# A change to a kernel

A Trainium2 kernel in Tile for eight cores. Each change is traced through the code before it is run; then its result is given, and at the end why.

## The inputs

From the reference program:

~~~python
kernel_name = 'mk_adaln_d1_jaxref_r4_bf691c'
~~~

The reference program's inputs, by name, type and shape, before any split over the cores:

~~~text
L0_attn_x: bfloat16 [8, 1024, 256]
L0_attn_ln_w: bfloat16 [256]
L0_attn_ln_b: bfloat16 [256]
L0_attn_in_proj_w: bfloat16 [256, 1312]
L0_attn_conv_w: bfloat16 [768, 4]
L0_attn_conv_b: bfloat16 [768]
L0_attn_dt_bias: bfloat16 [32]
L0_attn_A_log: bfloat16 [32]
L0_attn_D_skip: bfloat16 [32]
L0_attn_rms_w: bfloat16 [512]
L0_attn_out_proj_w: bfloat16 [512, 256]
L0_attn_mlp_w1: bfloat16 [256, 1024]
L0_attn_mlp_b1: bfloat16 [1024]
L0_attn_mlp_w2: bfloat16 [1024, 256]
L0_attn_mlp_b2: bfloat16 [256]
L0_ffn_w1_w: bfloat16 [1024, 256]
L0_ffn_w1_s: bfloat16 [1024]
L0_ffn_w2_w: bfloat16 [1024, 256]
L0_ffn_w2_s: bfloat16 [1024]
L0_ffn_h1_w: bfloat16 [1024, 1024]
L0_ffn_h1_s: bfloat16 [1024]
L0_ffn_h2_w: bfloat16 [1024, 1024]
L0_ffn_h2_s: bfloat16 [1024]
L0_ffn_w3_w: bfloat16 [256, 1024]
L0_ffn_w3_s: bfloat16 [256]
L0_c: bfloat16 [8, 256]
L0_wmod: bfloat16 [256, 1536]
~~~

## The kernel

This version passes the check below.

~~~python
import numpy as np
import ml_dtypes
from concourse import mybir
BF = mybir.dt.bfloat16
F32 = mybir.dt.float32
ACT = mybir.ActivationFunctionType
OP = mybir.AluOpType
G8 = [list(range(8))]
ALL = ("core_a", "core_b", "hbm")
BLK = (1, 2, 2, 2, 1)
NB = len(BLK)
TI = tuple(sum(BLK[:b]) for b in range(NB))
def input_shard_spec():
    return {
        "L0_attn_x": (ALL, None, None),
        "L0_c": (ALL, None),
        "L0_ffn_w1_w": (ALL, None),
        "L0_ffn_w2_w": (ALL, None),
        "L0_ffn_h1_w": (ALL, None),
        "L0_ffn_h2_w": (ALL, None),
        "L0_ffn_w3_w": (ALL, None),
    }
def _consts():
    k = np.arange(128)
    kk, ii = k[:, None], k[None, :]
    half = (kk // 64) == (ii // 64)
    ident = kk == ii
    tri64 = (kk <= ii) & half
    after = kk > ii
    ones = np.ones((128, 128), bool)
    first = np.broadcast_to(kk < 64, (128, 128))
    after1 = (kk > ii) & (kk < 64)
    ind = np.repeat(kk % 8 == np.arange(8)[None, :], 128, axis=1)
    gm = (kk % 64) <= np.arange(64)[None, :]
    c16 = np.concatenate([np.asarray(a, np.float32) for a in
                          (ident, tri64, after, ones, first, after1, ind, gm)], axis=1)
    s = (k // 8) % 4
    negb = -(s % 2).astype(np.float32)
    mv = (s < 2).astype(np.float32)
    c32 = np.stack([negb, mv, 1 - mv, mv - 1, mv], axis=1).astype(np.float32)
    return c16.astype(ml_dtypes.bfloat16), c32
def kernel(tc, ins, outs):
    nc = tc.nc
    out = outs[0]
    x_d = ins["L0_attn_x"]
    cst = tc.alloc_tile_pool(name="cst", bufs=1)
    wk = tc.alloc_tile_pool(name="wk", bufs=2)
    wk1 = tc.alloc_tile_pool(name="wk1", bufs=1)
    pd = tc.alloc_tile_pool(name="pd", bufs=2, space=_psum())
    pf = tc.alloc_tile_pool(name="pf", bufs=3, space=_psum())
    ps = tc.alloc_tile_pool(name="ps", bufs=3, space=_psum())
    def T(shape, dt, name, tag=None):
        return cst.tile(shape, dt, name=name, tag=tag or name)
    def bc(ap, axis, n):
        a = ap.unsqueeze(axis)
        shp = list(a.shape)
        shp[axis] = n
        return a.to_broadcast(shp)
    xs = T([128, 8, 256], BF, "xs")
    xv = x_d[0].rearrange("(i p) d -> p i d", p=128)
    nc.sync.dma_start(xs[:, 0:1, :], xv[:, 0:1, :])
    crow = T([128, 2], BF, "crow")
    nc.scalar.dma_start(crow[:], ins["L0_c"][:, :].rearrange("o (k p) -> p (o k)", p=128))
    wmod = T([128, 2, 1536], BF, "wmod", "x1")
    wmv = ins["L0_wmod"][:, :].rearrange("(k p) n -> p k n", p=128)
    nc.sync.dma_start(wmod[:, :, 0:512], wmv[:, :, 0:512])
    c16n, c32n = _consts()
    c16_d = nc.inline_tensor(c16n, name="c16_const")
    c32_d = nc.inline_tensor(c32n, name="c32_const")
    c16 = T([128, 1856], BF, "c16")
    c32 = T([128, 5], F32, "c32")
    nc.scalar.dma_start(c16[:, 0:768], c16_d[:, 0:768])
    ident = c16[:, 0:128]
    tri64, after, ones, first, after1 = (c16[:, 128 * j:128 * j + 128] for j in range(1, 6))
    ind = c16[:, 768:1792].rearrange("p (h i) -> p h i", h=8)
    gm = c16[:, 1792:1856]
    R_LW, R_LB, R_CB, R_RMS, R_B1, R_S1, R_S2, R_H1, R_H2, R_S3, R_B2 = 0, 2, 4, 10, 14, 22, 30, 38, 46, 54, 56
    nrow = 58
    rows = T([64, 128], BF, "rows")
    def rowload(eng, key, r0, n):
        eng.dma_start(rows[r0:r0 + n, :], ins[key][:].rearrange("(r c) -> r c", c=128))
    def rowb(key, n, name, eng):
        t = T([128, n], BF, name)
        eng.dma_start(t[:], ins[key][:].unsqueeze(0).to_broadcast([128, n]))
        return t
    w_in = T([128, 2, 1312], BF, "w_in")
    w_iv = ins["L0_attn_in_proj_w"][:, :].rearrange("(k p) n -> p k n", p=128)
    nc.sync.dma_start(w_in[:, :, 512:1312], w_iv[:, :, 512:1312])
    rowload(nc.gpsimd, "L0_attn_ln_w", R_LW, 2)
    rowload(nc.gpsimd, "L0_attn_ln_b", R_LB, 2)
    rowload(nc.gpsimd, "L0_attn_conv_b", R_CB, 6)
    dtb = rowb("L0_attn_dt_bias", 32, "dtb", nc.gpsimd)
    alog = rowb("L0_attn_A_log", 32, "alog", nc.gpsimd)
    cwr = T([6, 128, 4], BF, "cwr")
    nc.sync.dma_start(cwr[:], ins["L0_attn_conv_w"][:, :].rearrange("(r c) k -> r c k", c=128))
    nat = T([128, 2, 1024], BF, "nat", "x2")
    nat1 = wk1.tile([128, 2, 256], BF, name="nat1", tag="g2")
    nat3 = wk1.tile([32, 1024], BF, name="nat3", tag="hg")
    nc.sync.dma_start(nat1[:, 0, :], ins["L0_ffn_w1_w"][:, :])
    nc.sync.dma_start(nat1[:, 1, :], ins["L0_ffn_w2_w"][:, :])
    nc.sync.dma_start(nat[:, 0, :], ins["L0_ffn_h1_w"][:, :])
    nc.sync.dma_start(nat[:, 1, :], ins["L0_ffn_h2_w"][:, :])
    nc.sync.dma_start(nat3[:], ins["L0_ffn_w3_w"][:, :])
    nc.sync.dma_start(xs[:, 1:3, :], xv[:, 1:3, :])
    nc.sync.dma_start(c16[:, 768:1856], c16_d[:, 768:1856])
    nc.sync.dma_start(c32[:], c32_d[:, :])
    nc.sync.dma_start(w_in[:, :, 0:512], w_iv[:, :, 0:512])
    dsk = T([4, 8], BF, "dsk")
    nc.sync.dma_start(dsk[:], ins["L0_attn_D_skip"][:].rearrange("(r c) -> r c", c=8))
    rowload(nc.sync, "L0_attn_rms_w", R_RMS, 4)
    for key, r0 in (("L0_attn_mlp_b1", R_B1), ("L0_ffn_w1_s", R_S1),
                    ("L0_ffn_w2_s", R_S2), ("L0_ffn_h1_s", R_H1), ("L0_ffn_h2_s", R_H2)):
        rowload(nc.sync, key, r0, 8)
    rowload(nc.sync, "L0_ffn_w3_s", R_S3, 2)
    rowload(nc.sync, "L0_attn_mlp_b2", R_B2, 2)
    nc.sync.dma_start(wmod[:, :, 512:1536], wmv[:, :, 512:1536])
    wo = T([128, 4, 256], BF, "wo")
    nc.sync.dma_start(wo[:], ins["L0_attn_out_proj_w"][:, :].rearrange("(k p) n -> p k n", p=128))
    m1 = T([128, 2, 1024], BF, "m1")
    nc.sync.dma_start(m1[:], ins["L0_attn_mlp_w1"][:, :].rearrange("(k p) n -> p k n", p=128))
    m2 = T([128, 8, 256], BF, "m2")
    nc.sync.dma_start(m2[:], ins["L0_attn_mlp_w2"][:, :].rearrange("(k p) n -> p k n", p=128))
    nc.sync.dma_start(xs[:, 3:8, :], xv[:, 3:8, :])
    cols = T([128, 64], F32, "cols")
    kcol = T([128, 32], F32, "kcol")
    modb = T([128, 3, 256], BF, "modb")
    gw = T([128, 256], F32, "gw")
    gab2 = T([128, 256], BF, "gab2")
    mcol = T([128, 8], F32, "mcol")
    hres = T([128, 8, 256], BF, "hres")
    xn1 = T([128, 8, 256], BF, "xn1")
    XT = T([128, 2, 1024], BF, "XT")
    dtv = T([128, 8, 32], F32, "dtv")
    dah = T([128, 8, 4, 4, 8], BF, "dah")
    dal = T([128, 8, 4, 4, 8], BF, "dal")
    S = T([128, 512], BF, "S")
    dD = T([128, 4, 128], BF, "dD")
    dC = T([128, 6, 4, 128], BF, "dC")
    Ar = T([128, 32], F32, "Ar")
    cT = T([128, 2], BF, "cT")
    cB = T([128, 2, 128], BF, "cB")
    xpad = []
    for i in range(2):
        t = T([128, 16, 96], BF, f"xpad{i}")
        nc.vector.memset(t[:], 0.0)
        xpad.append(t)
    nh = T([128, 2], F32, "nh")
    nc.vector.memset(nh[:], -0.5)
    def rstd_of(mv, n, name):
        r = wk.tile([128, 2], F32, name=name + "r")
        v = wk.tile([128, 2], F32, name=name + "v")
        nc.gpsimd.tensor_scalar(v[:, 0:n], mv, 1e-5, None, op0=OP.add)
        nc.gpsimd.tensor_tensor(r[:, 0:n], v[:, 0:n], nh[:, 0:n], op=OP.pow)
        return r
    def ln_stats(src, n, name):
        st = wk.tile([128, 2, 6], F32, name=name + "st")
        mv = wk.tile([128, 2, 2], F32, name=name + "mv")
        for i in range(n):
            nc.vector.bn_stats(st[:, i, :], src[:, i, :])
            nc.vector.bn_aggr(mv[:, i, :], st[:, i, :])
        return mv, rstd_of(mv[:, 0:n, 1], n, name)
    def ln_apply(dst, src, n, stats):
        mv, r = stats
        for i in range(n):
            nc.vector.tensor_scalar(dst[:, i, :], src[:, i, :], mv[:, i, 0:1], r[:, i:i + 1],
                                    op0=OP.subtract, op1=OP.mult)
    def layernorm(dst, src, n, name):
        ln_apply(dst, src, n, ln_stats(src, n, name))
    def to_channels(dst, src, n, scale, bias, act=False):
        for k in range(2):
            tp = ps.tile([128, 2, 128], BF, name="tp", tag="sm")
            for i in range(n):
                nc.tensor.transpose(tp[:, i, :], src[:, i, 128 * k:128 * k + 128], ident)
            tv = tp[:, 0:n, :].rearrange("p a b -> p (a b)")
            if act:
                nc.scalar.activation(dst(k), tv, ACT.Identity, scale=scale(k), bias=bias(k))
            else:
                nc.vector.tensor_scalar(dst(k), tv, scale(k), bias(k), op0=OP.mult, op1=OP.add)
    def tap(m, k):
        return kcol[:, 8 + 6 * k + m:9 + 6 * k + m]
    def lnw(k):
        return cols[:, R_LW + k:R_LW + k + 1]
    def lnb(k):
        return cols[:, R_LB + k:R_LB + k + 1]
    def mod_rows(j):
        mp = pf.tile([128, 2, 256], F32, name="mp", tag="ff")
        for kt in range(2):
            nc.tensor.matmul(mp[:].rearrange("p a b -> p (a b)"), lhsT=cB[:, kt, :],
                             rhs=wmod[:, kt, 512 * j:512 * j + 512], start=kt == 0, stop=kt == 1)
        return mp
    def prep0():
        nc.scalar.activation(cT[:], crow[:], ACT.Silu)
        nc.vector.tensor_copy(cB[:], bc(cT[:], 2, 128))
        return mod_rows(0)
    def prep1():
        rps = ps.tile([128, 64], BF, name="rps", tag="sm")
        nc.tensor.transpose(rps[:, 0:10], rows[0:10, :], ident[0:10, 0:10])
        nc.vector.tensor_copy(cols[:, 0:10], rps[:, 0:10])
        kps = ps.tile([128, 64], BF, name="kps", tag="sm")
        for k in range(4):
            nc.tensor.transpose(kps[:, 8 + 6 * k:14 + 6 * k], cwr[:, :, k], ident[0:6, 0:6])
        nc.vector.tensor_copy(kcol[:, 8:32], kps[:, 8:32])
    def taps(ms, put):
        for m in ms:
            for k in range(4):
                put(dC[:, m, k, :], ident, tap(m, k))
    def on_act(o, i, sc):
        nc.scalar.activation(o, i, ACT.Copy, scale=sc)
    def on_dve(o, i, sc):
        nc.vector.tensor_scalar(o, i, sc, None, op0=OP.mult)
    def on_pool(o, i, sc):
        nc.gpsimd.tensor_scalar(o, i, sc, None, op0=OP.mult)
    def prep2():
        rps = ps.tile([128, 64], BF, name="rps", tag="sm")
        nc.tensor.transpose(rps[:, 0:nrow], rows[0:nrow, :], ident[0:nrow, 0:nrow])
        nc.scalar.copy(cols[:, 10:nrow], rps[:, 10:nrow])
        dsk16 = T([4, 8, 16], BF, "dsk16")
        nc.gpsimd.tensor_copy(dsk16[:], bc(dsk[:], 2, 16))
        kps = ps.tile([128, 64], BF, name="kps", tag="sm")
        nc.tensor.transpose(kps[:, 0:4], dsk16[:].rearrange("p a b -> p (a b)"), ident[0:4, 0:4])
        nc.scalar.copy(kcol[:, 0:4], kps[:, 0:4])
        for t in range(4):
            on_act(dD[:, t, :], ident, kcol[:, t:t + 1])
    def prep3():
        mc = ps.tile([128, 4, 2], F32, name="mc", tag="sm")
        for j in range(8):
            for kt in range(2):
                nc.tensor.matmul(mc[:, j // 2, j % 2:j % 2 + 1], lhsT=wmod[:, kt, 512 + 128 * j:640 + 128 * j],
                                 rhs=cT[:, kt:kt + 1], start=kt == 0, stop=kt == 1)
        ms4 = T([128, 4, 2], F32, "ms4")
        nc.vector.tensor_copy(ms4[:], mc[:])
        nc.vector.tensor_copy(mcol[:, 0:4:2], ms4[:, 1, :])
        nc.vector.tensor_scalar(mcol[:, 4:8:2], ms4[:, 2, :], 1.0, None, op0=OP.add)
        ga, gb = ms4[:, 0:4:3, :], T([128, 2, 2], F32, "gates")
        mg = T([128, 2, 2], F32, "mg")
        nc.vector.tensor_scalar(mg[:], ga, -1.0, 0.25, op0=OP.mult, op1=OP.max)
        nc.vector.tensor_tensor(mg[:], mg[:], ga, op=OP.max)
        sg = T([128, 2, 2], F32, "sg")
        nc.vector.tensor_scalar(sg[:], ga, 0.0, 2.0, op0=OP.is_ge, op1=OP.mult)
        nc.vector.scalar_tensor_tensor(gb[:], sg[:], -1.0, mg[:], op0=OP.add, op1=OP.mult)
        gv = T([128, 4, 2], F32, "gv")
        gh = T([128, 2], BF, "gh")
        nc.vector.tensor_copy(gv[:, 0, :], gb[:, 0, :])
        nc.vector.tensor_tensor(gv[:, 1, :], gb[:, 0, :], cols[:, R_B2:R_B2 + 2], op=OP.mult)
        nc.vector.tensor_tensor(gv[:, 2, :], gb[:, 1, :], cols[:, R_S3:R_S3 + 2], op=OP.mult)
        nc.vector.tensor_copy(gh[:], gv[:, 2, :])
        nc.vector.tensor_tensor(gv[:, 3, :], gv[:, 2, :], gh[:], op=OP.subtract)
        yield
        dg = wk1.tile([128, 4, 2, 128], BF, name="dg", tag="a")
        for v in range(4):
            for k in range(2):
                on_act(dg[:, v, k, :], ident, gv[:, v, k:k + 1])
        br = pf.tile([128, 2, 256], F32, name="br", tag="ff")
        bw = pf.tile([128, 256], F32, name="bw", tag="ff")
        for v in range(2):
            nc.tensor.matmul(br[:, v, :], lhsT=ones, rhs=dg[:, v, :, :].rearrange("p a b -> p (a b)"), start=True, stop=True)
        for v in range(2, 4):
            nc.tensor.matmul(bw[:], lhsT=ones, rhs=dg[:, v, :, :].rearrange("p a b -> p (a b)"), start=v == 2, stop=v == 3)
        nc.scalar.copy(modb[:, 2, :], br[:, 0, :])
        nc.scalar.copy(gab2[:], br[:, 1, :])
        nc.scalar.copy(gw[:], bw[:])
        yield
    mineA = wk1.tile([128, 2, 2, 128], BF, name="mineA", tag="a")
    mineB = T([128, 2, 8, 128], BF, "mineB", "x3")
    mineC = T([128, 8, 32], BF, "mineC")
    gA = T([128, 8, 512], BF, "gA")
    gB1 = T([128, 8, 1024], BF, "gB1")
    gB2 = T([128, 8, 1024], BF, "gB2")
    gC = T([128, 8, 256], BF, "gC")
    def gather(*pairs):
        with tc.collective(replica_groups=G8, shared_outs=[d[:] for d, _ in pairs], sems=len(pairs)) as cc:
            for (dst, src), recv in zip(pairs, cc.sems):
                cc.remote_dma_broadcast_einops(dst[:], src, remote_sem=recv, repeat="R p f -> S p R f")
            for (dst, src), recv in zip(pairs, cc.sems):
                cc.wait_inc(recv, 16, acquire=[dst[:]])
    def weights():
        ta = pf.tile([128, 4, 128], BF, name="ta", tag="ff")
        for w in range(2):
            for k in range(2):
                nc.tensor.transpose(ta[:, 2 * w + k, :], nat1[:, w, 128 * k:128 * k + 128], ident)
        nc.scalar.copy(mineA[:].rearrange("p a b c -> p (a b) c"), ta[:])
        yield
        for w in range(2):
            tb = pf.tile([128, 8, 128], BF, name="tb", tag="ff")
            for k in range(8):
                nc.tensor.transpose(tb[:, k, :], nat[:, w, 128 * k:128 * k + 128], ident)
            nc.scalar.copy(mineB[:, w, :, :], tb[:])
            yield
        tcp = pf.tile([128, 8, 32], BF, name="tcp", tag="ff")
        for k in range(8):
            nc.tensor.transpose(tcp[:, k, :], nat3[:, 128 * k:128 * k + 128], ident[0:32, 0:32])
        nc.scalar.copy(mineC[:], tcp[:])
        gather((gA, mineA[:].rearrange("p a b c -> p (a b c)")),
               (gB1, mineB[:, 0, :, :].rearrange("p b c -> p (b c)")),
               (gB2, mineB[:, 1, :, :].rearrange("p b c -> p (b c)")),
               (gC, mineC[:].rearrange("p b c -> p (b c)")))
    def A1(mt, kt):
        return gA[:, mt, 128 * kt:128 * kt + 128]
    def A2(mt, kt):
        return gA[:, mt, 256 + 128 * kt:256 + 128 * kt + 128]
    w3r = gC[:].rearrange("p r (k o) -> p k r o", k=8)
    EX = [dict() for _ in range(NB)]
    def norms(b):
        n, i0 = BLK[b], TI[b]
        hn = wk.tile([128, 2, 256], BF, name="hn")
        st = ln_stats(xs[:, i0:i0 + n, :], n, "la")
        yield
        ln_apply(hn, xs[:, i0:i0 + n, :], n, st)
        mp = EX[b].pop("mp", None)
        if mp is not None:
            nc.vector.scalar_tensor_tensor(hn[:, 0, :], mp[:, 1, :], 1.0, hn[:, 0, :], op0=OP.add, op1=OP.mult)
            nc.vector.tensor_tensor(hres[:, 0, :], hn[:, 0, :], mp[:, 0, :], op=OP.add)
        else:
            nc.vector.tensor_tensor(hn[:, 0:n], hn[:, 0:n], bc(modb[:, 1, :], 1, n), op=OP.mult)
            nc.vector.tensor_tensor(hres[:, i0:i0 + n, :], hn[:, 0:n], bc(modb[:, 0, :], 1, n), op=OP.add)
        hm = wk.tile([128, 2, 256], BF, name="hm")
        st = ln_stats(hres[:, i0:i0 + n, :], n, "lb")
        yield
        ln_apply(hm, hres[:, i0:i0 + n, :], n, st)
        if 0 < b < 4:
            yield
        to_channels(lambda k: XT[:, k, 128 * i0:128 * (i0 + n)], hm, n, lnw, lnb, act=b in (2, 3))
        if 0 < b < 4:
            yield
        dps = ps.tile([128, 2, 32], F32, name="dps", tag="sm")
        for i in range(n):
            for k in range(2):
                nc.tensor.matmul(dps[:, i, :], lhsT=XT[:, k, 128 * (i0 + i):128 * (i0 + i) + 128],
                                 rhs=w_in[:, k, 1280:1312], start=k == 0, stop=k == 1)
        nc.vector.tensor_tensor(dtv[:, i0:i0 + n, :], dps[:, 0:n], bc(dtb[:], 1, n), op=OP.add)
        yield
    def softplus(i0, i1):
        nc.scalar.activation(dtv[:, i0:i1, :], dtv[:, i0:i1, :], ACT.Softplus)
    def decay(b):
        n, i0 = BLK[b], TI[b]
        i1 = i0 + n
        ve = nc.vector
        da = wk1.tile([128, 2, 32], F32, name="da")
        ve.tensor_tensor(da[:, 0:n], dtv[:, i0:i1, :], bc(Ar[:], 1, n), op=OP.mult)
        ve.tensor_scalar(da[:, 0:n], da[:, 0:n], -87.0, None, op0=OP.max)
        for i in range(n):
            dav = bc(da[:, i, :].rearrange("p (r q) -> p r q", q=8), 2, 4)
            ve.tensor_copy(dah[:, i0 + i], dav)
            ve.tensor_tensor(dal[:, i0 + i], dav, dah[:, i0 + i], op=OP.subtract)
    def pre(b):
        n, i0 = BLK[b], TI[b]
        cs = ps.tile([128, 2, 128], F32, name="cs", tag="sm")
        for i in range(n):
            nc.tensor.matmul(cs[:, i, :], lhsT=dah[:, i0 + i].rearrange("p r s q -> p (r s q)"), rhs=tri64,
                             start=True, stop=False)
            nc.tensor.matmul(cs[:, i, :], lhsT=dal[:, i0 + i].rearrange("p r s q -> p (r s q)"), rhs=tri64,
                             start=False, stop=True)
        chi = wk1.tile([128, 2, 128], BF, name="chi")
        nc.vector.tensor_copy(chi[:, 0:n], cs[:, 0:n])
        W = wk1.tile([128, 2, 128], BF, name="W")
        nc.vector.scalar_tensor_tensor(W[:, 0:n], chi[:, 0:n], c32[:, 0:1], cs[:, 0:n], op0=OP.mult, op1=OP.add)
        LT = wk.tile([128, 2, 128], BF, name="LT")
        nc.vector.tensor_scalar(LT[:, 0:n], W[:, 0:n], c32[:, 3:4], c32[:, 4:5], op0=OP.mult, op1=OP.add)
        V = wk1.tile([128, 2, 128], BF, name="V")
        nc.vector.tensor_scalar(V[:, 0:n], W[:, 0:n], c32[:, 1:2], c32[:, 2:3], op0=OP.mult, op1=OP.add)
        Rr = []
        for i in range(n):
            R = wk.tile([128, 8, 128], BF, name="Rr")
            nc.vector.tensor_tensor(R[:], bc(V[:, i, :], 1, 8), ind, op=OP.mult)
            Rr.append(R)
        EX[b].update(LT=LT, Rr=Rr)
    def exps(b):
        n, i0 = BLK[b], TI[b]
        e = EX[b]
        LT = e["LT"]
        cu = ps.tile([128, 2, 5, 32], F32, name="cu", tag="sm")
        for j, lw in enumerate((tri64, after, ones, first, after1)):
            for src, st in ((dah, True), (dal, False)):
                nc.tensor.matmul(cu[:, 0:n, j, :].rearrange("p n (r q) -> p n r q", q=8), lhsT=lw,
                                 rhs=src[:, i0:i0 + n, :, 0, :], start=st, stop=not st)
        ed = wk.tile([128, 2, 5, 32], F32, name="ed")
        nc.scalar.activation(ed[:, 0:n].rearrange("p n a b -> p (n a b)"),
                             cu[:, 0:n].rearrange("p n a b -> p (n a b)"), ACT.Exp)
        e["ed"] = ed
        e["MT"] = [[] for _ in range(n)]
        yield
        for i in range(n):
            for r in range(0, 4, 2):
                MT = wk.tile([128, 16, 64], BF, name="MT", bufs=4)
                df = [pd.tile([128, 512], F32, name=f"df{rr}", tag="diff") for rr in range(2)]
                for rr in range(2):
                    q0 = 32 * (r + rr)
                    for jh in range(2):
                        nc.tensor.matmul(
                            df[rr][64 * jh:64 * jh + 64, :], lhsT=LT[q0:q0 + 32, i, 64 * jh:64 * jh + 64],
                            rhs=e["Rr"][i][q0:q0 + 32, :, 64 * jh:64 * jh + 64],
                            start=True, stop=True, tile_position=(q0, 64 * jh))
                for rr in range(2):
                    nc.scalar.activation(MT[:, 8 * rr:8 * rr + 8, :].rearrange("p h i -> p (h i)"), df[rr][:], ACT.Exp)
                e["MT"][i].append(MT)
                yield
    def inproj(b):
        n, i0 = BLK[b], TI[b]
        tb = 128 * n
        xpre = wk.tile([128, 6, 4 + 256], BF, name="xpre")
        if b == 0:
            nc.vector.memset(xpre[:, :, 0:4], 0.0)
        else:
            pt = 128 * BLK[b - 1]
            nc.gpsimd.tensor_copy(xpre[:, :, 0:4], EX[b - 1]["xpre"][:, :, pt:pt + 4])
        EX[b]["xpre"] = xpre
        for m in (4, 0, 2):
            mmp = pf.tile([128, 2, 256], F32, name="mmp", tag="ff")
            for j in range(2):
                for k in range(2):
                    nc.tensor.matmul(mmp[:, j, 0:tb], lhsT=w_in[:, k, 512 + 128 * (m + j):640 + 128 * (m + j)],
                                     rhs=XT[:, k, 128 * i0:128 * i0 + tb], start=k == 0, stop=k == 1)
            nc.scalar.copy(xpre[:, m:m + 2, 4:4 + tb], mmp[:, :, 0:tb])
            yield
    def conv(b):
        n, i0 = BLK[b], TI[b]
        tb = 128 * n
        e = EX[b]
        xpre = e["xpre"]
        xc = wk.tile([128, 6, 256], BF, name="xc")
        zs = wk.tile([128, 4, 256], BF, name="zs")
        e["xc"], e["zs"] = xc, zs
        for m in (4, 0, 2):
            cp = pd.tile([128, 2, 256], F32, name="cp", tag="diff")
            for j in range(2):
                for k in range(4):
                    nc.tensor.matmul(cp[:, j, 0:tb], lhsT=dC[:, m + j, k, :], rhs=xpre[:, m + j, 1 + k:1 + k + tb],
                                     start=k == 0, stop=k == 3)
            for j in range(2):
                nc.scalar.activation(xc[:, m + j, 0:tb], cp[:, j, 0:tb], ACT.Silu,
                                     bias=cols[:, R_CB + m + j:R_CB + m + j + 1])
            yield
        for m in range(0, 4, 2):
            mmp = pd.tile([128, 2, 256], F32, name="cp", tag="diff")
            for j in range(2):
                for k in range(2):
                    nc.tensor.matmul(mmp[:, j, 0:tb], lhsT=w_in[:, k, 128 * (m + j):128 + 128 * (m + j)],
                                     rhs=XT[:, k, 128 * i0:128 * i0 + tb], start=k == 0, stop=k == 1)
            nc.scalar.activation(zs[:, m:m + 2, 0:tb], mmp[:, :, 0:tb], ACT.Silu)
            yield
    def scan_a(b, i):
        e = EX[b]
        xc = e["xc"]
        if True:
            c = TI[b] + i
            t0 = 128 * i
            hs = [slice(t0, t0 + 64), slice(t0 + 64, t0 + 128)]
            xp = ps.tile([128, 5, 128], BF, name="xp", tag="sm")
            for t in range(4):
                nc.tensor.transpose(xp[:, t, :], xc[:, t, t0:t0 + 128], ident)
            nc.tensor.transpose(xp[:, 4, :], xc[:, 4, t0:t0 + 128], ident)
            xq = xpad[c % 2]
            xqw = xq[:].rearrange("p h (a e) -> p h a e", a=2)[:, :, :, 0:16]
            nc.vector.tensor_tensor(xqw, xp[:, 0:4, :].rearrange("p t (h a e) -> p (t h) a e", a=2, e=16),
                                    bc(dtv[:, c, :].rearrange("p (h a) -> p h a", a=2), 3, 16), op=OP.mult)
            Bt = wk.tile([128, 128], BF, name="Bt")
            nc.vector.tensor_copy(Bt[:], xp[:, 4, :])
            gp = ps.tile([128, 128], F32, name="gp", tag="sm")
            for jh in range(2):
                nc.tensor.matmul(gp[64 * jh:64 * jh + 64, 0:64], lhsT=xc[:, 4, hs[jh]], rhs=xc[:, 5, hs[jh]],
                                 start=True, stop=True, tile_position=(0, 64 * jh), skip_group_check=True)
            nc.tensor.matmul(gp[0:64, 64:128], lhsT=xc[:, 4, hs[0]], rhs=xc[:, 5, hs[1]],
                             start=True, stop=True, tile_position=(0, 0), skip_group_check=True)
            GT = wk.tile([128, 64], BF, name="GT")
            nc.vector.tensor_tensor(GT[:], gp[:, 0:64], gm, op=OP.mult)
            GO = wk.tile([64, 64], BF, name="GO")
            nc.vector.tensor_copy(GO[:], gp[0:64, 64:128])
            e["ch", i] = dict(xq=xq, xqw=xqw, Bt=Bt, GT=GT, GO=GO)
    def scan_x(b, i):
        e = EX[b]
        ed = e["ed"]
        h = e["ch", i]
        xqw = h["xqw"]
        if True:
            c = TI[b] + i
            def edh(j, p=128):
                return bc(ed[0:p, i, j, :].rearrange("p (h a) -> p h a", a=2), 3, 16)
            xd = None
            if c < 7:
                xd = wk.tile([128, 16, 2, 16], BF, name="xd")
                nc.gpsimd.tensor_tensor(xd[:], xqw, edh(1), op=OP.mult)
            xv = wk.tile([64, 16, 2, 16], BF, name="xv")
            nc.gpsimd.tensor_tensor(xv[:], xqw[0:64], edh(4, 64), op=OP.mult)
            h.update(xd=xd, xv=xv)
    def scan_s(b, i):
        e = EX[b]
        ed = e["ed"]
        if True:
            c = TI[b] + i
            S1 = Sd = None
            if c > 0:
                S1 = wk.tile([128, 512], BF, name="S1")
                nc.gpsimd.tensor_tensor(S1[:].rearrange("p (h e) -> p h e", e=16),
                                        S[:].rearrange("p (h e) -> p h e", e=16), bc(ed[:, i, 3, :], 2, 16), op=OP.mult)
            if 0 < c < 7:
                Sd = wk.tile([128, 32, 16], F32, name="Sd", bufs=1)
                nc.gpsimd.tensor_tensor(Sd[:], S[:].rearrange("p (h e) -> p h e", e=16),
                                        bc(ed[:, i, 2, :], 2, 16), op=OP.mult)
            e["st", i] = (S1, Sd)
    def scan_m(b, i):
        GT = EX[b]["ch", i]["GT"]
        for MT in EX[b]["MT"][i]:
            nc.vector.tensor_scalar(MT[:], MT[:], 1.0, None, op0=OP.min)
        for MT in EX[b]["MT"][i]:
            nc.vector.tensor_tensor(MT[:], MT[:], bc(GT[:], 1, 16), op=OP.mult)
    def scan_b(b, i):
        e = EX[b]
        xc, ed = e["xc"], e["ed"]
        h = e["ch", i]
        S1, Sd = e["st", i]
        xd, xv, Bt, GO = h["xd"], h["xv"], h["Bt"], h["GO"]
        if True:
            c = TI[b] + i
            t0 = 128 * i
            hs = [slice(t0, t0 + 64), slice(t0 + 64, t0 + 128)]
            yop = ps.tile([128, 512], F32, name="yop", tag="sm")
            lo_p = 0 if c > 0 else 64
            if c > 0:
                nc.tensor.matmul(yop[0:64, :], lhsT=xc[:, 5, hs[0]], rhs=S[:], start=True, stop=True,
                                 tile_position=(0, 0))
                nc.tensor.matmul(yop[64:128, :], lhsT=xc[:, 5, hs[1]], rhs=S1[:], start=True, stop=False,
                                 tile_position=(0, 64))
            nc.tensor.matmul(yop[64:128, :], lhsT=GO[:], rhs=xv[:].rearrange("p h a e -> p (h a e)"),
                             start=c == 0, stop=True, tile_position=(0, 64))
            yo = wk.tile([128, 32, 16], BF, name="yo")
            if c == 0:
                nc.gpsimd.memset(yo[0:64], 0.0)
            nc.vector.tensor_tensor(yo[lo_p:128], yop[lo_p:128].rearrange("p (h e) -> p h e", e=16),
                                    bc(ed[lo_p:128, i, 0, :], 2, 16), op=OP.mult)
            if c < 7:
                sp = ps.tile([128, 512], F32, name="sp", tag="sm")
                nc.tensor.matmul(sp[:], lhsT=Bt[:], rhs=xd[:].rearrange("p h a e -> p (h a e)"), start=True, stop=True)
                if c == 0:
                    nc.vector.tensor_copy(S[:], sp[:])
                else:
                    nc.vector.tensor_tensor(S[:], Sd[:].rearrange("p h e -> p (h e)"), sp[:], op=OP.add)
            h["yo"] = yo
    def gated_a(b, i):
        e = EX[b]
        xc, zs = e["xc"], e["zs"]
        if True:
            t0 = 128 * i
            h = e["ch", i]
            xq, MTs, yo = h["xq"], e["MT"][i], h["yo"]
            yps = [ps.tile([128, 4, 64], F32, name=f"yp{jh}", tag="sm") for jh in range(2)]
            for t in range(4):
                for par in range(2):
                    for s in range(4):
                        pr = 4 * t + s
                        hd = 2 * pr + par
                        for jh in range(2):
                            q0 = 64 * jh
                            nc.tensor.matmul(yps[jh][32 * s:32 * s + 32, t, :],
                                             lhsT=xq[q0:q0 + 64, pr, 32 * par:32 * par + 32],
                                             rhs=MTs[hd // 16][q0:q0 + 64, hd % 16, :],
                                             start=(t == 0 and par == 0), stop=False,
                                             skip_group_check=True, tile_position=(q0, 32 * s))
            yg = wk.tile([128, 4, 128], BF, name="yg")
            for jh in range(2):
                sl = slice(t0 + 64 * jh, t0 + 64 * jh + 64)
                for t in range(4):
                    nc.tensor.matmul(yps[jh][:, t, :], lhsT=dD[:, t, :], rhs=xc[:, t, sl], start=False,
                                     stop=False, skip_group_check=True)
                for t in range(4):
                    nc.tensor.matmul(yps[jh][:, t, :], lhsT=yo[:, 8 * t:8 * t + 8, :].rearrange("p h e -> p (h e)"),
                                     rhs=ident[:, 64 * jh:64 * jh + 64], start=False, stop=t == 3,
                                     skip_group_check=True)
                nc.vector.tensor_tensor(yg[:, :, 64 * jh:64 * jh + 64], yps[jh][:], zs[:, :, sl], op=OP.mult)
            y2 = wk.tile([128, 4, 128], BF, name="y2")
            nc.gpsimd.tensor_tensor(y2[:], yg[:], yg[:], op=OP.mult)
            h["yg"], h["y2"] = yg, y2
    def gated_b(b, i):
        e = EX[b]
        h = e["ch", i]
        yg, y2 = h["yg"], h["y2"]
        if i == 0:
            e["o2"] = wk.tile([128, 2, 256], BF, name="o2")
        o2 = e["o2"]
        if True:
            c = TI[b] + i
            op_ = ps.tile([128, 257], F32, name="op_", tag="sm")
            for t in range(4):
                nc.tensor.matmul(op_[:, 0:256], lhsT=yg[:, t, :], rhs=wo[:, t, :], start=t == 0, stop=t == 3)
            for t in range(4):
                nc.tensor.matmul(op_[:, 256:257], lhsT=y2[:, t, :], rhs=ones[:, 0:1], start=t == 0, stop=t == 3)
            ms = wk.tile([128, 1], F32, name="ms")
            nc.vector.tensor_scalar(ms[:], op_[:, 256:257], 1.0 / 512, None, op0=OP.mult)
            rs = rstd_of(ms[:], 1, "rs")
            nc.vector.scalar_tensor_tensor(o2[:, i, :], op_[:, 0:256], rs[:, 0:1], hres[:, c, :],
                                           op0=OP.mult, op1=OP.add)
    def norm2(b):
        n, i0 = BLK[b], TI[b]
        e = EX[b]
        h2 = wk.tile([128, 2, 256], BF, name="h2", tag="hn")
        layernorm(h2, e["o2"], n, "lc")
        e["h2"] = h2
    def tr2(b):
        n = BLK[b]
        i0 = TI[b]
        h2T = wk.tile([128, 2, 256], BF, name="h2T")
        to_channels(lambda k: h2T[:, k, 0:128 * n], EX[b]["h2"], n, lnw, lnb, act=b == 0)
        EX[b]["h2T"] = h2T
    def mlp1(b):
        tb = 128 * BLK[b]
        e = EX[b]
        h2T = e["h2T"]
        a = wk1.tile([128, 8, 256], BF, name="a")
        e["a"] = a
        for m in range(0, 8, 2):
            if b > 1 and m % 4 == 0:
                mmp = pd.tile([128, 2, 256], F32, name="cp", tag="diff")
            else:
                mmp = pf.tile([128, 2, 256], F32, name="mmp", tag="ff")
            for j in range(2):
                for k in range(2):
                    nc.tensor.matmul(mmp[:, j, 0:tb], lhsT=m1[:, k, 128 * (m + j):128 + 128 * (m + j)],
                                     rhs=h2T[:, k, 0:tb], start=k == 0, stop=k == 1)
            for j in range(2):
                nc.scalar.activation(a[:, m + j, 0:tb], mmp[:, j, 0:tb], ACT.Relu,
                                     bias=cols[:, R_B1 + m + j:R_B1 + m + j + 1])
            yield
    def base(b):
        n, i0 = BLK[b], TI[b]
        EX[b]["xb"] = xb = wk.tile([128, 2, 256], BF, name="xb")
        nc.gpsimd.tensor_tensor(xb[:, 0:n], xs[:, i0:i0 + n, :], bc(gab2[:], 1, n), op=OP.add)
    def mlp2(b):
        n, i0 = BLK[b], TI[b]
        e = EX[b]
        o2, a = e["o2"], e["a"]
        xb = e["xb"]
        for i in range(n):
            c = i0 + i
            mo = pf.tile([128, 256], F32, name="mo", tag="ff")
            for k in range(8):
                nc.tensor.matmul(mo[:], lhsT=a[:, k, 128 * i:128 * i + 128], rhs=m2[:, k, :],
                                 start=k == 0, stop=k == 7)
            at = wk.tile([128, 256], BF, name="at")
            nc.vector.tensor_tensor(at[:], mo[:], o2[:, i, :], op=OP.add)
            nc.vector.tensor_tensor(at[:], at[:], modb[:, 2, :], op=OP.mult)
            nc.vector.tensor_tensor(xn1[:, c, :], at[:], xb[:, i, :], op=OP.add)
            yield
        h3 = wk.tile([128, 2, 256], BF, name="h3", tag="hm")
        st = ln_stats(xn1[:, i0:i0 + n, :], n, "ld")
        yield
        ln_apply(h3, xn1[:, i0:i0 + n, :], n, st)
        e["h3"] = h3
    def tr3(b):
        n = BLK[b]
        h3T = wk.tile([128, 2, 256], BF, name="h3T")
        to_channels(lambda k: h3T[:, k, 0:128 * n], EX[b]["h3"], n, lambda k: mcol[:, 4 + 2 * k:5 + 2 * k],
                    lambda k: mcol[:, 2 * k:2 * k + 1])
        EX[b]["h3T"] = h3T
    def ffn1(b):
        tb = 128 * BLK[b]
        h3T = EX[b]["h3T"]
        hg = wk1.tile([128, 8, 256], BF, name="hg")
        EX[b]["hg"] = hg
        for m in range(8):
            uv = pf.tile([128, 2, 256], F32, name="mmp", tag="ff")
            for k in range(2):
                nc.tensor.matmul(uv[:, 0, 0:tb], lhsT=A1(m, k), rhs=h3T[:, k, 0:tb], start=k == 0, stop=k == 1)
            for k in range(2):
                nc.tensor.matmul(uv[:, 1, 0:tb], lhsT=A2(m, k), rhs=h3T[:, k, 0:tb], start=k == 0, stop=k == 1)
            su = wk.tile([128, 256], BF, name="su")
            nc.scalar.activation(su[:, 0:tb], uv[:, 0, 0:tb], ACT.Silu, scale=cols[:, R_S1 + m:R_S1 + m + 1])
            nc.vector.scalar_tensor_tensor(hg[:, m, 0:tb], uv[:, 1, 0:tb], cols[:, R_S2 + m:R_S2 + m + 1],
                                           su[:, 0:tb], op0=OP.mult, op1=OP.mult)
            if m % 2:
                yield
    hold, held = [], []
    def release():
        hold.pop()
        for g in held:
            g()
        held.clear()
    def ffnh(b, src, w, R_, name):
        tb = 128 * BLK[b]
        src = EX[b][src]
        dst = (T([128, 8, 256], BF, name, "x1") if name == "g1" else
               wk1.tile([128, 8, 256], BF, name=name))
        EX[b][name] = dst
        for m in range(0, 8, 2):
            hp = pf.tile([128, 2, 256], F32, name="mmp", tag="ff")
            for j in range(2):
                for k in range(8):
                    nc.tensor.matmul(hp[:, j, 0:tb], lhsT=w[:, m + j, 128 * k:128 * k + 128], rhs=src[:, k, 0:tb],
                                     start=k == 0, stop=k == 7)
            def gelus(m=m, hp=hp):
                for j in range(2):
                    nc.scalar.activation(dst[:, m + j, 0:tb], hp[:, j, 0:tb], ACT.Gelu,
                                         scale=cols[:, R_ + m + j:R_ + m + j + 1])
            if hold:
                held.append(gelus)
            else:
                gelus()
            yield
    def ffn3(b):
        n, i0 = BLK[b], TI[b]
        g2 = EX[b]["g2"]
        ov = out[:, :, :].rearrange("r (i p) d -> p r i d", p=128)
        parts = 2 if b == NB - 1 else 1
        w = 256 // parts
        wps = []
        for i in range(n):
            for h in range(parts):
                wp = pf.tile([128, 256], F32, name="mo", tag="ff")
                for k in range(8):
                    nc.tensor.matmul(wp[:, 0:w], lhsT=g2[:, k, 128 * i:128 * i + 128],
                                     rhs=w3r[:, k, 8 // parts * h:8 // parts * (h + 1)], start=k == 0, stop=k == 7)
                wps.append((i, slice(w * h, w * h + w), wp))
            yield
        ots = [wk.tile([128, 256], F32, name="ot") for _ in range(n)]
        ofs = [wk.tile([128, 256], BF, name="of") for _ in range(n)]
        for i, o, wp in wps:
            nc.vector.tensor_tensor(ots[i][:, o], wp[:, 0:w], gw[:, o], op=OP.mult)
            nc.vector.tensor_tensor(ofs[i][:, o], ots[i][:, o], xn1[:, i0 + i, o], op=OP.add)
        ogs = [(T([128, 8, 256], BF, f"og{i0 + i}", "x2" if (i0 + i) % 2 == 0 else "x3"), ofs[i][:])
               for i in range(n)]
        gather(*ogs)
        for i, (og, _) in enumerate(ogs):
            nc.sync.dma_start(ov[:, :, i0 + i, :], og[:])
        yield
    def run(g):
        for _ in g:
            pass
    def chain(*gs):
        for g in gs:
            yield from g
    def take(g, k):
        for _ in range(k):
            if next(g, g) is g:
                return
    def mixer(b, nn, fh=iter(()), ex=None):
        n = BLK[b]
        scan_s(b, 0)
        scan_a(b, 0)
        scan_x(b, 0)
        yield
        if n > 1:
            scan_a(b, 1)
            scan_x(b, 1)
            yield
        scan_b(b, 0)
        if n > 1:
            scan_s(b, 1)
        yield
        gated_a(b, 0)
        take(nn, 1)
        yield
        if n > 1:
            scan_m(b, 1)
            scan_b(b, 1)
        gated_b(b, 0)
        yield
        if n > 1:
            gated_a(b, 1)
            take(nn, 1)
            yield
        if ex is not None:
            hold.append(1)
            take(ex, 2)
            take(fh, 1)
        if n > 1:
            gated_b(b, 1)
        norm2(b)
        if ex is not None:
            take(ex, 1)
            take(fh, 1)
            run(ex)
            release()
            take(fh, 1)
        else:
            yield
            yield
        tr2(b)
        yield
        run(mlp1(b))
        run(nn)
        yield
        base(b)
        if b == 0:
            yield from mlp2(b)
        else:
            run(mlp2(b))
    def interleave(*gs):
        gs = list(gs)
        while gs:
            for g in list(gs):
                if next(g, g) is g:
                    gs.remove(g)
                else:
                    yield
    def prologue():
        n0, n1, n2, w, p3 = norms(0), norms(1), norms(2), weights(), prep3()
        m = mixer(0, iter(()))
        take(n0, 1)
        EX[0]["mp"] = mp = prep0()
        take(n0, 1)
        prep1()
        taps((4, 5), on_dve)
        nc.scalar.activation(Ar[:], alog[:], ACT.Exp)
        taps((0, 1), on_act)
        run(n0)
        nc.vector.tensor_scalar(Ar[:], Ar[:], -1.0, None, op0=OP.mult)
        taps((2, 3), on_pool)
        nc.vector.tensor_scalar(modb[:, 1, :], mp[:, 1, :], 1.0, None, op0=OP.add)
        nc.vector.tensor_copy(modb[:, 0, :], mp[:, 0, :])
        softplus(0, 1)
        decay(0)
        take(n1, 1)
        run(inproj(0))
        pre(0)
        run(conv(0))
        take(n1, 1)
        e0 = exps(0)
        take(e0, 1)
        take(m, 1)
        run(e0)
        take(n1, 2)
        prep2()
        scan_m(0, 0)
        run(n1)
        for t in range(4):
            on_pool(wo[:, t, :], wo[:, t, :], cols[:, R_RMS + t:R_RMS + t + 1])
        softplus(1, 1 + BLK[1])
        take(m, 1)
        decay(1)
        pre(1)
        e1, ip = exps(1), inproj(1)
        take(e1, 1)
        run(w)
        take(e1, 1)
        take(m, 1)
        take(e1, 1)
        take(ip, 1)
        take(e1, 1)
        take(p3, 1)
        take(ip, 1)
        take(m, 1)
        take(e1, 1)
        take(ip, 1)
        run(e1)
        cv = conv(1)
        f1 = ffn1(0)
        fh = chain(ffnh(0, "hg", gB1, R_H1, "g1"), ffnh(0, "g1", gB2, R_H2, "g2"))
        n3, ex = norms(3), exps(2)
        take(cv, 2)
        scan_s(1, 0)
        take(m, 1)
        take(n2, 1)
        take(cv, 1)
        take(m, 2)
        scan_a(1, 0)
        scan_x(1, 0)
        run(p3)
        take(m, 1)
        scan_a(1, 1)
        scan_x(1, 1)
        scan_m(1, 0)
        scan_b(1, 0)
        scan_s(1, 1)
        take(n2, 1)
        take(m, 2)
        take(n2, 1)
        run(m)
        take(n2, 1)
        tr3(0)
        run(cv)
        run(n2)
        take(f1, 1)
        scan_m(1, 1)
        gated_a(1, 0)
        take(f1, 1)
        scan_b(1, 1)
        take(f1, 1)
        gated_b(1, 0)
        gated_a(1, 1)
        run(f1)
        softplus(TI[2], TI[3])
        decay(2)
        take(fh, 1)
        gated_b(1, 1)
        take(fh, 1)
        norm2(1)
        take(n3, 1)
        take(fh, 3)
        tr2(1)
        take(fh, 1)
        run(mlp1(1))
        take(n3, 1)
        run(fh)
        base(1)
        pre(2)
        run(mlp2(1))
        ip, f3 = inproj(2), ffn3(0)
        take(ex, 2)
        take(ip, 1)
        take(ex, 1)
        take(ip, 1)
        take(ex, 1)
        take(f3, 1)
        run(ex)
        tr3(1)
        run(ip)
        run(f3)
        EX[3]["nn"] = n3
    Eng = mybir.EngineType
    with tc.manual_schedule(engines={Eng.Activation, Eng.PE, Eng.DVE, Eng.Pool}):
        prologue()
        for b in range(1, NB):
            f3 = ffn3(b - 1) if b > 1 else iter(())
            last = b + 1 == NB
            f1 = ffn1(b)
            fh = chain(ffnh(b, "hg", gB1, R_H1, "g1"), ffnh(b, "g1", gB2, R_H2, "g2"))
            if 1 < b and b + 2 < NB:
                softplus(TI[b + 2], TI[b + 2] + BLK[b + 2])
            cv = conv(b + 1) if not last else iter(())
            if last:
                take(f3, 1)
                tr3(b)
                run(f3)
            elif b > 1:
                ip = inproj(b + 1)
                take(ip, 2)
                take(f3, 1)
                run(ip)
                take(f3, 1)
                take(cv, 1)
                tr3(b)
                run(f3)
                take(cv, 1)
            else:
                take(EX[3]["nn"], 1)
                take(cv, 2)
            if last:
                run(f1)
                run(fh)
                break
            ex = exps(b + 2) if b + 2 < NB else None
            m = mixer(b + 1, norms(b + 3) if b + 3 < NB else iter(()), fh, ex)
            take(f1, 1)
            take(cv, 1)
            if b == 1:
                take(EX[3]["nn"], 1)
            elif ex is not None:
                decay(b + 2)
            take(f1, 1)
            if b == 1:
                run(EX[3]["nn"])
            elif ex is not None:
                pre(b + 2)
            take(m, 1)
            take(cv, 1)
            take(f1, 1)
            if BLK[b + 1] > 1:
                take(m, 1)
            run(cv)
            scan_m(b + 1, 0)
            run(f1)
            if b == 1:
                softplus(TI[3], TI[4])
            for j, _ in enumerate(m):
                take(fh, 1)
                if b == 1 and j == 1:
                    decay(3)
                if b == 1 and j == 2:
                    pre(3)
            run(fh)
        run(ffn3(NB - 1))
    for p in (ps, pf, pd, wk1, wk, cst):
        p.release()
def _psum():
    import concourse.bass as bass
    return bass.MemoryType.PSUM
~~~

## The check

Each version is built for the chip and then run in the instruction-level simulator with its race detector on. The run must end, and the outputs must be finite and agree with the reference within bounds. A version can fail by a data race, a semaphore race, a deadlock, NaN or inf, wrong values, a read of memory that it has not written, or a refusal by the build. The simulator fills memory that was never written with NaN and refuses most reads of bytes that still belong to an earlier tile. Tile gives a tile its slot at its first write; tiles of one tag take their slots in the order in which the code first writes them, while other ready work may be reordered; a deadlock over slots is found when the kernel is built. The race detector takes semaphore waits and drains, with what follows from them, as order. Queue order serves between TensorE's matmuls and transposes, except in the row-tile case below; on another engine it does not order a compute instruction's write after an earlier compute instruction's read, whatever the distance. It also counts as data races, when nothing orders them, two engines on one PSUM bank and 32-partition quadrant, reads included; two matmuls from different row tiles of one tiling mode into one bank and quadrant; and two Pool instructions in which different Q7 cores both read or both write the same 16 partitions, the cores being counted from each operand's start partition. A wait on an engine's compute instruction covers its earlier compute instructions. Most reads of SBUF or PSUM bytes last written under another tensor's name are refused, padding included.

## Change 1, to the kernel above

~~~diff
--- before.py
+++ after.py
@@ -246,7 +246,7 @@
         nc.vector.tensor_copy(gh[:], gv[:, 2, :])
         nc.vector.tensor_tensor(gv[:, 3, :], gv[:, 2, :], gh[:], op=OP.subtract)
         yield
-        dg = wk1.tile([128, 4, 2, 128], BF, name="dg", tag="a")
+        dg = T([128, 4, 2, 128], BF, "dg")
         for v in range(4):
             for k in range(2):
                 on_act(dg[:, v, k, :], ident, gv[:, v, k:k + 1])
@@ -852,22 +852,23 @@
         take(m, 2)
         scan_a(1, 0)
         scan_x(1, 0)
-        run(p3)
-        take(m, 1)
         scan_a(1, 1)
         scan_x(1, 1)
+        take(n2, 1)
+        take(m, 1)
+        take(cv, 1)
         scan_m(1, 0)
+        run(p3)
+        take(m, 2)
         scan_b(1, 0)
         scan_s(1, 1)
-        take(n2, 1)
-        take(m, 2)
-        take(n2, 1)
         run(m)
         take(n2, 1)
+        run(cv)
         tr3(0)
-        run(cv)
+        take(n2, 1)
+        take(f1, 1)
         run(n2)
-        take(f1, 1)
         scan_m(1, 1)
         gated_a(1, 0)
         take(f1, 1)
~~~

### Trace

1. The hunks, in order.
- Hunk 1: `dg` moves from `wk1` tag "a" (1 buffer) to `cst` under its own tag "dg", same shape [128,4,2,128] BF, 2048 B per partition.
- Hunk 2: the prologue is reordered. `scan_a(1,1)`/`scan_x(1,1)` come earlier, then one `n2` step, one `m` step, a new `take(cv,1)`, `scan_m(1,0)`, `run(p3)`, two `m` steps, `scan_b(1,0)`, `scan_s(1,1)`, `run(m)`. Then `n2`, `run(cv)`, `tr3(0)`, `n2`, one `f1` step, `run(n2)`. Tags touched include sm, diff, ff, a, hn, hm, xc/zs, S1, Sd.

2. Space for `dg`. The `cst` tags sum to about 121088 B (largest: `gB1`, `gB2` 16384 each, `gA` 8192). `wk` is 28192 × 2 + 8192 (MT) + 2048 (Sd) = 66624. `wk1` is 14080; its tag "a" stays 4096 because `a` is the largest there. The total is 201792, and 203840 with `dg`. The Trainium skill's SBUF page leaves about 208 KiB, 212992 B, usable. About 9 KB remain.

3. Tag "a" order. It was `mineA`, `dg`, `a(0)`; now it is `mineA`, `a(0)`. Had `dg` kept the tag, `run(p3)` after `mlp1(0)` would write `dg` before `mlp2(0)` reads `a(0)`: ACT would wait on a slot freed only by matmuls that need p3's `modb`. Does that cycle remain? `dg` owns its bytes, so it does not. `a(0)` waits for the `mineA` gather sends, issued earlier in `run(w)`, just as the old `dg` write did.

4. Which `m` steps run where? `mixer(0)` yields ten times: scans, `scan_b`, `gated_a`, `gated_b`, `norm2`, empty, `tr2`, `mlp1`, first `mlp2` part, stats. Before the hunk, seven are taken. `take(m,1)` runs `mlp1(0)`; `take(m,2)` runs `base`, the `mlp2` product and the "ld" stats; `run(m)` writes `h3`.
`base` reads `gab2` and `mlp2` reads `modb[:, 2, :]`. Both are written by `nc.scalar.copy` in `run(p3)`, which stands before `take(m, 2)`. `gw` is first read by `ffn3(0)`, later still. The reads have writers.

5. p3 itself: its first part, through `gv`, ran earlier at `take(p3,1)`. `dg` is filled by eight ACT copies over v=0..3, k=0..1, all 1024 elements, then read by the `ones` matmuls. `br` and `bw` take two of three ff slots and are copied out before the next ff tile, `mo`. The mlp1 `mmp` tiles ahead are drained by Relu in the same order.

6. `n2` steps: `norms(2)` yields after la stats, hres/lb stats, hm, channels, dtv. First was taken before. New order: part 2 before `mlp1(0)`, part 3 after `run(m)`, part 4 after `tr3(0)`, part 5 in `run(n2)`. Part 2 reads `modb` rows 0 and 1, written before `softplus(0, 1)`, so p3 is not needed.
Does tag hm (2 slots) jam? Now `h3(0)` is written first, then `hm(2)`; `tr3(0)` frees the first, part 4 the second. `hm(0)` and `hm(1)` were read already. Tag hn: `h2(0)` was read in `tr2(0)`, step 7, before `hn(2)` is written. Both fit.

7. Conv: three steps had filled `xc` before `scan_a(1,0)`, so `scan_a(1,1)` finds columns 128 to 255 written for m=0..5. The fourth step writes `zs` m=0,1, `run(cv)` m=2,3, both before `gated_a(1,0)`. Its diff tiles are consumed by Silu; `run(e1)` has finished with that tag.

8. Scan state. `scan_a(1,1)` has c=2 and rewrites `xpad[0]`, last read in `gated_a(0,0)`, step 3. Chunks 1 and 2 hold both slots of Bt, GT, GO, xd, xv; chunk 0's last reads lie in `scan_b(0,0)` and `scan_m(0,0)`. `Sd` (bufs=1) is written by `scan_s(1,0)`, read by `scan_b(1,0)`, then rewritten by `scan_s(1,1)`: that order is kept. `S` is likewise read by `scan_b(1,0)` before its update, and `scan_s(1,1)` follows the update.

9. FFN start: `take(f1,1)` enters `ffn1(0)` after `tr3(0)` stored `h3T`; `h3` came from `run(m)`. `hg` replaces `nat3`, last read in `weights()`. The remaining `f1` takes plus `run(f1)` complete the four steps before `fh`. The two dtv tiles from `run(n2)` precede `softplus(TI[2], TI[3])`.

10. Weighing: every moved reader keeps its writer ahead and no rotating tag gains a third live tile. The riskiest access is `modb[:, 2, :]` and `gab2` in `mlp2(0)`/`base(0)`, closed by `run(p3)` before `take(m, 2)`, with the slot cycle closed by `dg = T(...)`. The forecast is a pass.

Verdict before the run: it passes the check (chance of passing: 94 in 100).

### Result

The version passed the check.

## Why change 1 passed

A near version deadlocked:

~~~text
concourse.bass_interp.DeadlockException: Deadlock detected!
Tile dg_921 (needed by I-922, InstActivation from kernel.py::208) is waiting for a slot of tag 'a' of pool 'wk1' (bufs=1); all of that tag's slots are held by a_882.
If the tiles on a line above must be live at the same time, raise bufs= for their tag or give some of them another tag.
Core 0, ins I-923, InstActivation from kernel.py::208 deadlocked waiting for instruction I-922, InstActivation from kernel.py::208 to start in instruction I-923
Core 0, ins I-924, InstActivation from kernel.py::208 deadlocked waiting for instruction I-923, InstActivation from kernel.py::208 to start in instruction I-924
[cut]
~~~

From that version to this one:

~~~diff
--- before.py
+++ after.py
@@ -247,5 +247,5 @@
         nc.vector.tensor_tensor(gv[:, 3, :], gv[:, 2, :], gh[:], op=OP.subtract)
         yield
-        dg = wk1.tile([128, 4, 2, 128], BF, name="dg", tag="a")
+        dg = T([128, 4, 2, 128], BF, "dg")
         for v in range(4):
             for k in range(2):
~~~

The riskiest place is `dg`, written by `run(p3)`. Hunk 2 moves `run(p3)` behind the `take(m,1)` that runs `mlp1(0)`. By then `a` of block 0 has been written, and its readers, the `mo` matmuls of `mlp2(0)`, come only in the later `take(m, 2)`.

With `dg` in tag "a" of `wk1` (bufs=1), its first write needs the slot of `a`. That is the near version's message: `dg_921` "is waiting for a slot of tag 'a'", held by `a_882`, at activations from the `on_act` copies. The printed part stops at Activation. The likely closing leg is TensorE: under `tc.manual_schedule` the `ones` matmuls on `dg` stand ahead of the `mo` matmuls that would free `a`, and they wait for `dg`.

The line that prevents it is `dg = T([128, 4, 2, 128], BF, "dg")`, the only line by which the two versions differ. It gives `dg` its own tag in `cst`, so the tag's order is just `mineA`, then `a`. The deciding rule, from the stated check and the message, is that a tile takes its slot at its first write and a bufs=1 tag holds one live tile.

The kernel before the change kept the shared tag safe by running `run(p3)` before `mlp1(0)`. The data order also holds: `gab2` and `modb[:, 2, :]` are written in `run(p3)`, ahead of `base(0)` and `mlp2(0)`.

On a chip. No chip run of this version is shown, and a pass in the simulator leaves that open.

The trace in hindsight. Step 3 decided it: it found the slot cycle that the near version's run shows, and that `dg` with its own bytes leaves it.

One leg in step 3 is false: "a slot freed only by matmuls that need p3's `modb`". The `mo` matmuls read `a` and `m2`; `modb[:, 2, :]` is read by the VectorE multiply after them. What likely holds them back is TensorE order behind the `ones` matmuls on `dg`.

The recounted numbers agree: 121088 + 66624 + 14080 = 201792 bytes, 203840 with `dg`; ten yields in `mixer(0)`, seven taken earlier; five steps in `norms(2)`.

The pass settles the doubts about tags hm and hn, the earlier `scan_a(1,1)`, and the late `run(p3)`, for the simulator only.

To carry over. When a reorder moves the first write of one tile past the first write of another in the same single-buffer tag, check whether the earlier tile's last reader is queued behind work that needs the later tile; a tag of its own removes that wait, if the space allows.
